# Graph layer: normalised rows gathered, summed per destination, MLP, residual

A Trainium2 kernel in raw Bass, and a series of changes to it. Each change is traced through the code, then its result is given.

Seven groups of node rows are centred by matmuls against `centring`, squared on the scalar engine, scaled and clipped at zero on the Vector engine into `h_a`, and stored to `h_table` by the sync queue. The edges then run as 124 chunks of 1664, in 31 turns of four slots: GpSimd gathers source rows, while some tiles are picked by the tensor engine through key comparisons made mostly on the scalar engine. The Vector engine reduces each chunk but the last two, the tensor engine scatters every chunk into a 64-column window, and `accumulate` adds the window into `agg`, whose lower 64 partitions also receive the turned node rows. A two-layer network with a residual turns parts of `agg` into the output. Every engine runs its own program, and counting semaphores such as `meta_loaded`, `odd_half_zeroed`, `parted` and `accumulated` order them.

## The inputs

The reference program's inputs, by name, type and shape:

~~~text
x: float32 [6250, 64]
src: int32 [206250]
dst: int32 [206250]
edge_attr_64: float32 [206250, 64]
L0_gnn_W1: float32 [64, 64]
L0_gnn_b1: float32 [64]
L0_gnn_W2: float32 [64, 64]
L0_gnn_b2: float32 [64]
~~~

## The kernel

This version passes the check below. Parts that the changes do not touch are left out, as marked.

~~~python
from contextlib import ExitStack
import numpy as np
import concourse.bass as bass
from concourse import mybir
from concourse.alu_op_type import AluOpType as ALU
ACT = mybir.ActivationFunctionType
F32 = mybir.dt.float32
I32 = mybir.dt.int32
U8 = mybir.dt.uint8
AX_X = mybir.AxisListType.X
P = 128
D = 64
EPS = 1e-5
ROW_BYTES = 4 * D
N_NODES = 6250
N_EDGES = 206250
NODES_PER_PART = -(-N_NODES // P)
NODES_PAD = NODES_PER_PART * P
GROUP = 7
N_GROUPS = NODES_PER_PART // GROUP
assert N_GROUPS * GROUP == NODES_PER_PART
TILES_PER_CHUNK = 13
CHUNK = TILES_PER_CHUNK * P
N_CHUNKS = -(-N_EDGES // CHUNK)
EDGES_PAD = N_CHUNKS * CHUNK
SLOTS = 4
PAIR = 2
PAIRS = SLOTS // PAIR
TURNS = N_CHUNKS // SLOTS
assert TURNS * SLOTS == N_CHUNKS
MARGIN = 8
WIN = 64
AGG_COLS = MARGIN + NODES_PAD + WIN
BLOCK = 64
ENDS = 2
SEGMENT_STEPS = 3
N_BLOCKS = NODES_PAD // BLOCK
BANK = 512
TURN_ROWS = (4, GROUP - 4)
TURNS_BESIDE = ((0, 1), (2, 3), (4, 5), (6,))
FIRST_HALF = 4
NEAR_CHUNKS, FAR_CHUNKS = slice(0, 3 * SLOTS), slice(3 * SLOTS, N_CHUNKS)
PART = 192
FIRST_PART_TURN = 2
LOOP_PARTS = TURNS - FIRST_PART_TURN
LOOP_NODES = LOOP_PARTS * PART
LAST_NODES = 6048
END_PARTS = ((LOOP_NODES, LAST_NODES), (LAST_NODES, NODES_PAD))
END_COLS = NODES_PAD - LOOP_NODES
PENULT, LAST = LOOP_PARTS, LOOP_PARTS + 1
N_PARTS = LOOP_PARTS + len(END_PARTS)
PARTS = [(k * PART, (k + 1) * PART) for k in range(LOOP_PARTS)] + list(END_PARTS)
LAST_CHUNK = -(-LAST_NODES * N_EDGES // (N_NODES * CHUNK)) + 1
assert LOOP_NODES < LAST_NODES and N_CHUNKS - SLOTS < LAST_CHUNK < N_CHUNKS
WEIGHT_LOADS = 9
PE_MAX = 4
END_LATE = 3
END_EARLY = TILES_PER_CHUNK - END_LATE
CHUNKS_FREE = 2
CANDS_FREE = CHUNKS_FREE * PE_MAX
CAND = GROUP
ROWS_AT = (28, 16)
ROWS_A_LOAD = 16
ROW_TILES = (TURNS - 1) * PAIRS * sum(ROWS_AT) // P
def row_chunk(k):
    half = -(-P * (k + 1) // sum(ROWS_AT)) - 1
    return half // PAIRS + 1, half % PAIRS * PAIR + (k + 1) % PAIR
ROW_CHUNKS = [row_chunk(k) for k in range(ROW_TILES)]
PE_SPARED = ROW_CHUNKS[2::5]
assert (TURNS - 1, SLOTS - 1) not in ROW_CHUNKS and len(set(ROW_CHUNKS)) == ROW_TILES
assert len(PE_SPARED) % PE_MAX == 0
KEY_BLOCKS = N_GROUPS
KEYS_BEHIND = 1
POOL_LOW = 3
NEAR_GROUPS = sum(len(g) for g in TURNS_BESIDE[:3])
PAIRED = -(-GROUP // 2)
CAND_BANKS = 4
F16 = mybir.dt.float16
BF16 = mybir.dt.bfloat16
SCALE = 2048.0
assert D ** 0.5 * SCALE < 65504
ROUND = 1.5 * 2.0 ** 23
def pe_tiles(t, u):
    return PE_MAX - int((t, u) in PE_SPARED) if (t, u) != (0, 0) else 0
def row_tiles(t, u):
    return int((t, u) in ROW_CHUNKS)
def pool_tiles(t, u):
    return TILES_PER_CHUNK - pe_tiles(t, u) - row_tiles(t, u)
def pe_before(t, u, i=0):
    return sum(pe_tiles(c // SLOTS, c % SLOTS) for c in range(t * SLOTS + u)) + i
def pool_through(t, u):
    return sum(pool_tiles(k, u) for k in range(t + 1))
def rows_through(t, u):
    return P * (sum(k <= t for k, slot in ROW_CHUNKS if slot == u))
# ... lines 95 to 98 left out
def cand_bank(t, u, i):
    return pe_before(t, u, i) % CAND_BANKS
def bank_uses_before(t, u, i):
    before = pe_before(t, u, i)
    return before - CAND_BANKS + 1 if before >= CAND_BANKS else None
def row_share(t, h, edges):
    begin = ((t - 1) * PAIRS + h) * sum(ROWS_AT) + (ROWS_AT[0] if edges else 0)
    return range(begin, min(begin + ROWS_AT[edges], P * ROW_TILES))
def x_piece(g):
    return slice(g * PAIRED * P, (g + 1) * PAIRED * P)
def build(nc, x_nodes, x_cols, x_t, src_t, src_rows, src_keys, src_cands, dst_t, base_t, edges_t, w1, b1, w2, b2, out):
    h_table = nc.dram_tensor("h_table", [NODES_PAD, D], F32, kind="Internal").ap()
    h_bytes = h_table.rearrange("n d -> (n d)").bitcast(U8)
    h_store = h_table.rearrange("(a p b) d -> p a (b d)", a=N_GROUPS, p=P)
    key_table = nc.dram_tensor("key_table", [P, P * PE_MAX], F16, kind="Internal").ap()
    with ExitStack() as ctx:
        def sb(name, shape, dt=F32):
            return ctx.enter_context(nc.sbuf_tensor(name, shape, dt))
        def sem(name):
            return ctx.enter_context(nc.semaphore(name))
        x_c = sb("x_c", [2 * D, N_GROUPS * PAIRED * P])
        h_a = sb("h_a", [P, NODES_PER_PART, D])
        centring = sb("centring", [2 * D, 2 * D])
        edge_sum = x_c[:, 0:TILES_PER_CHUNK * D].rearrange("p (r d) -> p r d", d=D)
        x_sq = sb("x_sq", [P, NODES_PER_PART, D])
        part_x = sb("part_x", [2 * D, PART // 2])
        part_z1 = sb("part_z1", [2 * D, PART // 2])
        part_out = sb("part_out", [2 * D, PART // 2])
        end_x = sb("end_x", [2 * D, END_COLS // 2])
        end_z1 = sb("end_z1", [2 * D, END_COLS // 2])
        end_out = sb("end_out", [2 * D, END_COLS // 2])
        near_sum = sb("near_sum", [P, TILES_PER_CHUNK])
# ... lines 131 to 210 left out
        ps_edge = ctx.enter_context(nc.psum_tensor("ps_edge", [P, 2 * BANK], F32))
        ps = [ctx.enter_context(nc.psum_tensor(f"ps{i}", [P, BANK], F32)) for i in range(2)] + \
            [ps_edge[:, i * BANK:(i + 1) * BANK] for i in range(2)]
        edge_near = ps_edge[:, 0:TILES_PER_CHUNK * D].rearrange("p (r d) -> p r d", d=D)
        ps_cand = [ctx.enter_context(nc.psum_tensor(f"ps_cand{i}", [P, BANK], F32)) for i in range(CAND_BANKS)]
        wide_bank = ps_cand[:CAND_BANKS - 1] + ps
        group_bank = [bank[:, 0:GROUP * D].rearrange("p (b d) -> p b d", d=D) for bank in wide_bank]
        keys_bank = ps_cand[CAND_BANKS - 1]
        x_loaded = [sem(f"x_loaded{g}") for g in range(N_GROUPS)]
        meta_loaded = sem("meta_loaded")
        keys_loaded = sem("keys_loaded")
        near_centred = sem("near_centred")
        near_squared = sem("near_squared")
        near_summed = sem("near_summed")
        near_std_ready = sem("near_std_ready")
        centring_made = sem("centring_made")
        part_loaded = sem("part_loaded")
        second_begun = sem("second_begun")
        store_begun = sem("store_begun")
        part_ends_made = sem("part_ends_made")
        weights_loaded = sem("weights_loaded")
        consts_made = sem("consts_made")
        iota_made = sem("iota_made")
        odd_half_zeroed = sem("odd_half_zeroed")
        ident_made = sem("ident_made")
        dve_step = sem("dve_step")
        centred = sem("centred")
# ... lines 238 to 300 left out
        def slot_rows(t, u):
            shift = 1 - row_tiles(t, u)
            return gath_wide[u][:, shift:shift + TILES_PER_CHUNK, :]
        def gather_rows(rows, idx, tiles, signal, released=None):
            for r in range(tiles):
                if released is not None and r in released:
                    nc.gpsimd.wait_ge(cands_ready, released[r])
                nc.gpsimd.indirect_dma_start(
                    out=rows[:, r, :], out_offset=None, in_=h_table,
                    in_offset=bass.IndirectOffsetOnAxis(ap=idx[:, r:r + 1], axis=0),
                ).then_inc(signal, 16)
        def first(t):
            return isinstance(t, int) and t == 0
        def back(t, u, n):
            turns = (n - u + SLOTS - 1) // SLOTS
            return t - turns, u - n + turns * SLOTS
        def near(t, u):
            return u > 0 or not first(t)
        def iota_grid(n):
            return iota_f[:, 0:n].unsqueeze(1).to_broadcast([P, TILES_PER_CHUNK, n])
        def alone(t, u):
            return isinstance(t, int) and (t, u) == (TURNS - 1, SLOTS - 1)
        def scatter_window(t, u):
            return ps[1][:, 0:WIN] if alone(t, u) else ps[0][:, u % PAIR * WIN:(u % PAIR + 1) * WIN]
        def scatter_ends(u, bank, signal):
            for k in range(ENDS):
                last = nc.tensor.matmul(bank[k * D:(k + 1) * D, :], ends[u][:, k, :], onehot[u][:, k, :],
                                        start=True, stop=True)
            last.then_inc(signal, 1)
# ... lines 330 to 335 left out
        def turn_bank(g, k):
            return g % 2 * len(TURN_ROWS) + k
        def group_rows(g):
            return slice(g * GROUP, (g + 1) * GROUP)
        def first_layer(nodes, n, out, done):
            layer_of(agg[:, MARGIN + nodes:MARGIN + nodes + n], n, out, done)
# ... lines 342 to 346 left out
        def first_relu(out, bank, ready):
            nc.scalar.activation(out, bank, ACT.Relu, bias=b1_sb[:, 0:1]).then_inc(ready, 1)
# ... lines 349 to 353 left out
        def add_residual(out, x, bank, ready):
            nc.vector.scalar_tensor_tensor(out=out, in0=bank, scalar=b2_sb[:, 0:1], in1=x, op0=ALU.add,
                                           op1=ALU.add).then_inc(ready, 1)
        part_bank = [ps[1][:, k * (PART // 2):(k + 1) * (PART // 2)] for k in range(2)]
        def end_cols(part):
            start, stop = END_PARTS[part - LOOP_PARTS]
            return slice((start - LOOP_NODES) // 2, (stop - LOOP_NODES) // 2)
# ... lines 361 to 365 left out
                        end_bank(part, 0), done)
        block = ctx.enter_context(nc.Block())
        @block.sync
        def _(sp):
            sp.dma_start(x_c[:, x_piece(1)], x_cols[:, x_piece(1)]).then_inc(x_loaded[1], 16)
            sp.dma_start(idx_all[:, 0:SLOTS, :], src_t[:, 0:SLOTS, :]).then_inc(first_idx_loaded, 16)
            for g in range(3, N_GROUPS, 2):
                sp.dma_start(x_c[:, x_piece(g)], x_cols[:, x_piece(g)]).then_inc(x_loaded[g], 16)
            sp.dma_start(src_k[:, :], src_keys).then_inc(keys_loaded, 16)
            for h in range(PAIRS):
                sp.dma_start(edge_pair[h][:, :, :, :], edges_t[:, h * PAIR:(h + 1) * PAIR, :, :]
                             ).then_inc(edge_loaded[h], 16)
            for g in range(N_GROUPS):
                sp.wait_ge(h_ready, g + 1)
                sp.dma_start(h_store[:, g, :], h_a[:, group_rows(g), :].rearrange("p b d -> p (b d)")
                             ).then_inc(h_stored, 16)
            sp.wait_ge(keys_made, 1)
            sp.dma_start(key_table, key_h[:, :]).then_inc(keys_stored, 16)
            sp.wait_ge(keys_stored, 16)
            for h in range(1, PAIRS):
# ... lines 386 to 417 left out
            sp.dma_start(idx_all[:, SLOTS:, :], src_t[:, SLOTS:, :]).then_inc(late_idx_loaded, 16)
            sp.dma_start(row_idx[:, :], src_rows).then_inc(row_idx_loaded, 16)
            for half in range(2):
                rows = slice(half * D, (half + 1) * D)
# ... lines 422 to 425 left out
            sp.dma_start(end_x[:, :], x_t[:, LOOP_NODES // 2:]).then_inc(weights_loaded, 16)
            sp.wait_ge(row_at_made, 1)
            sp.wait_ge(h_stored, 16 * N_GROUPS)
            for t in range(1, FIRST_PART_TURN + 1):
# ... lines 430 to 469 left out
            sp.wait_ge(out_stored, 16 * N_PARTS)
        @block.gpsimd
        def _(pool):
            nc.gpsimd.iota(iota_i[:, :], [[1, P]], base=0, channel_multiplier=0).then_inc(iota_made, 1)
            nc.gpsimd.iota(iota_p[:, :], [[0, 1]], base=0, channel_multiplier=1).then_inc(iota_made, 1)
            nc.gpsimd.iota(key_iota_i[:, :], [[P, KEY_BLOCKS]], base=0, channel_multiplier=1).then_inc(iota_made, 1)
            part_ends = part_ends_i[:, :].rearrange("p (t u) -> p t u", u=SLOTS)
            nc.gpsimd.iota(part_ends[:, :, 0:1], [[PART, TURNS], [0, 1]], base=-PART, channel_multiplier=0
                           ).then_inc(part_ends_made, 1)
            nc.gpsimd.iota(part_ends[:, :, 1:SLOTS], [[PART, TURNS], [0, SLOTS - 1]], base=0, channel_multiplier=0
                           ).then_inc(part_ends_made, 1)
            def gather_first():
                for r in range(TILES_PER_CHUNK):
                    nc.gpsimd.indirect_dma_start(
                        out=slot_rows(0, 0)[:, r, :], out_offset=None, in_=x_nodes,
                        in_offset=bass.IndirectOffsetOnAxis(ap=idx_all[:, 0, r:r + 1], axis=0),
                    ).then_inc(gathered[0], 16)
            def gather_chunk(t, u):
                if (t, u) == (1, 0):
                    pool.wait_ge(late_idx_loaded, 16)
                pool.wait_ge(summed, t * SLOTS + (u + 1))
                n, m, k = pool_tiles(t, u), pe_tiles(t, u), row_tiles(t, u)
                released = {i * n // m: pe_before(t, u, i) + 1 for i in range(m)}
                if not alone(t, u):
                    gather_rows(slot_rows(t, u)[:, k:, :], idx_all[:, t * SLOTS + u, k:], n, gathered[u], released)
                    return
                early = n - END_LATE
                gather_rows(slot_rows(t, u)[:, m:, :], idx_all[:, t * SLOTS + u, m:], early, gathered[u],
                            {r: count for r, count in released.items() if r < early})
                gather_rows(slot_rows(t, u)[:, END_EARLY:, :], idx_all[:, t * SLOTS + u, END_EARLY:], END_LATE, gathered_late,
                            {r - early: count for r, count in released.items() if r >= early})
            pool.sem_inc(summed, SLOTS)
            pool.sem_inc(cands_ready, CANDS_FREE)
            pool.wait_ge(first_idx_loaded, 16)
            gather_first()
            pool.wait_ge(h_stored, 16 * N_GROUPS)
            for t in range(TURNS):
                for u in range(SLOTS):
                    if (t, u) != (0, 0):
                        gather_chunk(t, u)
            pool.wait_ge(flag_ready, 1)
            flag = pool.value_load(outside_i[0:1, 0:1], min_val=0, max_val=P)
            with pool.If(flag > 0):
                with pool.Fori(0, N_CHUNKS) as c:
                    pool.wait_ge(g_free, c + 1)
                    pool.wait_ge(g_idx_loaded, c * 16 + 16)
                    pool.sem_inc(slot_taken, 1)
                    gather_rows(gath[0], idx_again, TILES_PER_CHUNK, g_gathered)
        @block.scalar
        def _(act):
            for g in range(0, N_GROUPS, 2):
                act.dma_start(x_c[:, x_piece(g)], x_cols[:, x_piece(g)]).then_inc(x_loaded[g], 16)
            act.dma_start(dst_i[:, :, :], dst_t).then_inc(meta_loaded, 16)
            act.dma_start(base_i[:, :], base_t.partition_broadcast(P)).then_inc(meta_loaded, 16)
            act.dma_start(src_c[:, :, :], src_cands).then_inc(meta_loaded, 16)
            act.wait_ge(consts_made, 1)
            nc.scalar.activation(root_seen[:, :], eps_col[:, :], ACT.Sqrt)
            def square(g):
                act.wait_ge(centred, g + 1)
                nc.scalar.activation(x_sq[:, group_rows(g), :], group_bank[g], ACT.Square
                                     ).then_inc(squared, 1)
            def deviation(groups):
                j = slice(groups[0] * GROUP, (groups[-1] + 1) * GROUP)
                act.wait_ge(summed_sq, groups[-1] + 1)
                nc.scalar.activation(row_std[:, j], row_ssq[:, j], ACT.Sqrt, bias=eps_col[:, 0:1],
                                     scale=1.0 / D).then_inc(std_ready, 1)
            for g in range(FIRST_HALF + 1):
                square(g)
            deviation(range(FIRST_HALF))
            for g in range(FIRST_HALF + 1, N_GROUPS):
                square(g)
            deviation(range(FIRST_HALF, N_GROUPS))
            def spread_keys():
                act.wait_ge(keys_spread, 1)
                nc.scalar.activation(key[1], keys_bank[:, 0:P * PE_MAX], ACT.Copy).then_inc(key_loaded[0], 16)
            for g in range(N_GROUPS):
                act.wait_ge(h_ready, g + 1)
                nc.scalar.activation(table_hi[:, g, :, :], h_a[:, group_rows(g), :].rearrange("p b d -> p d b"),
                                     ACT.Copy, scale=SCALE).then_inc(table_hi_made, 1)
                if g == KEYS_BEHIND:
                    spread_keys()
            def zero_odd_half():
                act.wait_ge(ident_made, 1)
                nc.scalar.activation(agg[D:2 * D, :], iota_f[D:2 * D, 0:1].to_broadcast([D, AGG_COLS]), ACT.Copy,
                                     scale=0.0).then_inc(odd_half_zeroed, 1)
            agg_rows = agg[0:D, MARGIN:MARGIN + NODES_PAD].rearrange("d (a p b) -> d a b p", a=N_GROUPS, b=GROUP)
            def copy_turned(g):
                for k, n in enumerate(TURN_ROWS):
                    b = sum(TURN_ROWS[:k])
                    act.wait_ge(turned, g * len(TURN_ROWS) + k + 1)
                    nc.scalar.activation(agg_rows[:, g, b:b + n, :],
                                         ps[turn_bank(g, k)][0:D, 0:n * P].rearrange("d (b p) -> d b p", p=P),
                                         ACT.Copy).then_inc(turned_copied, 1)
            def copy_edges(t, u):
                if u % PAIR == 0 or first(t):
                    act.wait_ge(edge_loaded[u // PAIR], t * 16 + 16)
                nc.scalar.activation(edge_near, edge[u], ACT.Copy).then_inc(edge_copied, 1)
            def key_differences(t, u):
                n = pe_tiles(t, u) * P
                if u % PAIR == 0 or first(t):
                    act.wait_ge(key_loaded[u // PAIR], t * 16 + 16)
                if u >= 2 or not first(t):
                    act.wait_ge(cands_ready, pe_before(*back(t, u, 1)) + CANDS_FREE)
                for a in range(KEY_BLOCKS):
                    last = nc.scalar.activation(keyhot[u % 2][:, a, 0:n], key[u][:, P * PE_MAX - n:], ACT.Abs,
                                                bias=key_bias[:, a:a + 1])
                last.then_inc(key_distances, 1)
            def key_hots(t, u):
                n = pe_tiles(t, u) * P
                act.wait_ge(key_distances, t * SLOTS + u - 1)
                nc.scalar.activation(keyhot[u % 2][:, :, 0:n], keyhot[u % 2][:, :, 0:n], ACT.Relu,
                                     bias=hot_bias[:, 0:1], scale=-1.0 / SCALE).then_inc(act_hots, 1)
            def compare_keys(t, u):
                key_differences(t, u)
                key_hots(t, u)
            def copy_next(t, u):
                act.wait_ge(parted, t * SLOTS + u)
                copy_edges(t, u)
            def near_square():
                act.wait_ge(near_centred, 1)
                nc.scalar.activation(msg, slot_rows(0, 0), ACT.Square).then_inc(near_squared, 1)
            def near_deviation():
                act.wait_ge(near_summed, 1)
                nc.scalar.activation(near_std[:, :], near_ssq[:, :], ACT.Sqrt, bias=eps_col[:, 0:1], scale=1.0 / D
                                     ).then_inc(near_std_ready, 1)
            act.sem_inc(act_hots, 2)
            act.wait_ge(key_bias_made, 1)
            for g in TURNS_BESIDE[0]:
                copy_turned(g)
            compare_keys(0, 2)
            near_square()
            near_deviation()
            for g in TURNS_BESIDE[1]:
                copy_turned(g)
            compare_keys(0, 3)
            for g in TURNS_BESIDE[2]:
                copy_turned(g)
            act.wait_ge(turned_copied, NEAR_GROUPS * len(TURN_ROWS))
            copy_edges(0, 1)
            compare_keys(1, 0)
            for g in TURNS_BESIDE[3]:
                copy_turned(g)
            copy_next(0, 2)
            zero_odd_half()
            for u in range(1, SLOTS):
                copy_next(*back(1, u, 2))
                compare_keys(1, u)
            act.wait_ge(weights_loaded, 16 * WEIGHT_LOADS)
            for t in range(FIRST_PART_TURN, TURNS):
                for u in range(SLOTS):
                    if u == SLOTS - 1:
                        act.wait_ge(layer1_done, t - (FIRST_PART_TURN - 1))
                        first_relu(part_z1[:, :], part_bank[0], z1_ready)
                    copy_next(*back(t, u, 2))
                    compare_keys(t, u)
            copy_next(TURNS - 1, SLOTS - 2)
            act.wait_ge(layer1_done, PENULT + 1)
# ... lines 627 to 641 left out
                act.wait_ge(again_layer1, LAST + 1)
                first_relu(end_z1[:, end_cols(LAST)], end_bank(LAST, 0), again_z1)
        @block.vector
        def _(dve):
            steps = [0]
            def then(ins):
                steps[0] += 1
                ins.then_inc(dve_step, 1)
                dve.wait_ge(dve_step, steps[0])
            nc.vector.memset(ones_col[:, :], 1.0)
            nc.vector.memset(hot_bias[:, :], 1.0 / SCALE)
            nc.vector.memset(eps_col[:, :], EPS).then_inc(consts_made, 1)
            dve.wait_ge(iota_made, 3)
            nc.vector.tensor_copy(key_iota[:, :], key_iota_i[:, :])
            nc.vector.tensor_scalar(key_bias[:, :], key_iota_i[:, :], -1.0, None, ALU.mult).then_inc(key_bias_made, 1)
            nc.vector.tensor_copy(iota_pf[:, :], iota_p[:, :])
            then(nc.vector.tensor_copy(iota_f[:, :], iota_i[:, :]))
            nc.vector.tensor_scalar(ident[:, :], iota_f[:, :], iota_pf[:, 0:1], None,
                                    ALU.is_equal).then_inc(ident_made, 1)
            dve.wait_ge(ident_made, 1)
            for half in (slice(0, D), slice(D, 2 * D)):
                nc.vector.memset(centring[half, D - half.start:2 * D - half.start], 0.0).then_inc(centring_made, 1)
                nc.vector.tensor_scalar(centring[half, half], ident[half, half], -1.0 / D, None, ALU.add
                                        ).then_inc(centring_made, 1)
            nc.vector.tensor_scalar(row_pick[:, 1, :], iota_pf[:, 0:1].to_broadcast([P, P]), 1.0, None, ALU.is_equal
                                    ).then_inc(row_picked, 1)
            def quotient(out, steps_of, n):
                then(nc.vector.tensor_scalar(steps_of[0], n, 1.0 / CAND, -(CAND // 2) / CAND, ALU.mult, ALU.add))
                then(nc.vector.tensor_scalar(steps_of[1], steps_of[0], ROUND, None, ALU.add))
                return nc.vector.tensor_scalar(out, steps_of[1], -ROUND, None, ALU.add)
            def compare_first_keys():
                dve.wait_ge(key_loaded[0], 16)
                for a in range(KEY_BLOCKS):
                    last = nc.vector.tensor_scalar(keyhot[1][:, a, :], key[1], key_iota[:, a:a + 1], 1.0 / SCALE,
                                                   ALU.is_equal, ALU.mult)
                last.then_inc(keyhot_ready, 1)
            def square_sums(g):
                dve.wait_ge(squared, g + 1)
                nc.vector.tensor_reduce(row_ssq[:, group_rows(g)], x_sq[:, group_rows(g), :], AX_X,
                                        ALU.add).then_inc(summed_sq, 1)
            def inverse(half, groups):
                j = slice(groups[0] * GROUP, (groups[-1] + 1) * GROUP)
                dve.wait_ge(std_ready, half + 1)
                then(nc.vector.reciprocal(row_rstd[:, j], row_std[:, j]))
            def scaled(g):
                nc.vector.scalar_tensor_tensor(
                    out=h_a[:, group_rows(g), :], in0=group_bank[g], scalar=0.0,
                    in1=row_rstd[:, group_rows(g)].unsqueeze(2).to_broadcast([P, GROUP, D]),
                    op0=ALU.max, op1=ALU.mult).then_inc(h_ready, 1)
            for g in range(FIRST_HALF + 1):
                square_sums(g)
            dve.wait_ge(keys_loaded, 16)
            quotient(key_h[:, :], quot_k, src_k[:, :]).then_inc(keys_made, 1)
            inverse(0, range(FIRST_HALF))
            for g in range(FIRST_HALF + 1, N_GROUPS):
                scaled(g - FIRST_HALF - 1)
                square_sums(g)
            for g in range(N_GROUPS - FIRST_HALF - 1, FIRST_HALF):
                scaled(g)
            inverse(1, range(FIRST_HALF, N_GROUPS))
            for g in range(FIRST_HALF, N_GROUPS):
                scaled(g)
# ... lines 704 to 711 left out
            def candidate_masks(t):
                n = SLOTS * PE_MAX
                return nc.vector.tensor_tensor(cand_mask[:, bass.ds(t * n, n), :],
                                               cand[:, bass.ds(t * SLOTS, SLOTS), :].rearrange("p c r -> p (c r)").unsqueeze(2)
                                               .to_broadcast([P, n, CAND]),
                                               iota_f[:, 0:CAND].unsqueeze(1).to_broadcast([P, n, CAND]),
                                               ALU.is_equal).then_inc(masks_made, 1)
            def candidate_numbers():
                then(nc.vector.tensor_copy(src_cf[:, :, :], src_c[:, :, :]))
                then(quotient(quot_c0[:, :, :], (quot_c0[:, :, :], quot_c1[:, :, :]), src_cf[:, :, :]))
                then(nc.vector.scalar_tensor_tensor(out=cand[:, :, :], in0=quot_c0[:, :, :], scalar=-float(CAND),
                                                    in1=src_cf[:, :, :], op0=ALU.mult, op1=ALU.add))
            def sides(chunks, k):
                r = k * (TILES_PER_CHUNK - 1)
                then(nc.vector.tensor_tensor(side[:, chunks, k, :], dst_i[:, chunks, :], dst_i[:, chunks, r:r + 1]
                                             .to_broadcast([P, chunks.stop - chunks.start, TILES_PER_CHUNK]),
                                             ALU.is_equal))
            def window_places(chunks):
                then(nc.vector.tensor_tensor(offset[:, chunks, :], dst_i[:, chunks, 0:TILES_PER_CHUNK:TILES_PER_CHUNK - 1],
                                             base_i[:, chunks].unsqueeze(2)
                                             .to_broadcast([P, chunks.stop - chunks.start, ENDS]), ALU.subtract))
                nc.vector.tensor_copy(place[:, chunks, 0], offset[:, chunks, 0])
                then(nc.vector.scalar_tensor_tensor(out=place[:, chunks, 1], in0=side[:, chunks, 0, TILES_PER_CHUNK - 1],
                                                    scalar=0.5, in1=offset[:, chunks, 1], op0=ALU.mult, op1=ALU.add))
            def covered_edges():
                then(nc.vector.tensor_tensor(stray[:, :, :], side[:, :, 0, :], side[:, :, 1, :], ALU.max))
            def least_covered():
                then(nc.vector.tensor_reduce(side_min[:, :], stray[:, :, :], mybir.AxisListType.XY, ALU.min))
            def outside_edges():
                then(nc.vector.tensor_reduce(place_max[:, :], place[:, :, :], mybir.AxisListType.XY, ALU.max))
                then(nc.vector.tensor_reduce(place_min[:, :], place[:, :, :], mybir.AxisListType.XY, ALU.min))
                then(nc.vector.tensor_copy(base_f[:, :], base_i[:, :]))
                dve.wait_ge(part_ends_made, 2)
                then(nc.vector.tensor_tensor(room[:, :], base_i[:, :], part_ends_i[:, :], ALU.subtract))
                then(nc.vector.tensor_reduce(least_room[:, :], room[:, :], AX_X, ALU.min))
# ... lines 747 to 755 left out
                nc.vector.scalar_tensor_tensor(out=outside[:, :], in0=last_base[:, :],
                                               scalar=float(LAST_NODES + MARGIN), in1=outside_1[:, :],
                                               op0=ALU.is_lt, op1=ALU.max).then_inc(outside_ready, 1)
            def begin_picks(t, u):
                if pe_before(t, u):
                    dve.wait_ge(selected, pe_before(t, u))
                if u == 0:
                    dve.wait_ge(masks_made, t + 1)
            def mask_candidates(t, u, i):
                c = t * SLOTS + u
                mask = cand_mask[:, bass.ds(c * PE_MAX + (PE_MAX - pe_tiles(t, u) + i), 1), :]
                dve.wait_ge(cands_ready, pe_before(t, u, i) + (1 + CANDS_FREE))
                nc.vector.tensor_tensor(picked[i][:, :, :],
                                        ps_cand[cand_bank(t, u, i)][:, 0:D * CAND].rearrange("p (d b) -> p d b", b=CAND),
                                        mask.to_broadcast([P, D, CAND]), ALU.mult).then_inc(masked, 1)
            def add_candidates(t, u, i):
                column = i if alone(t, u) else TILES_PER_CHUNK - pe_tiles(t, u) + i
                dve.wait_ge(masked, pe_before(t, u, i) + 1)
                nc.vector.tensor_reduce(slot_rows(t, u)[:, column, :], picked[i][:, :, :], AX_X, ALU.add).then_inc(selected, 1)
            def window_onehot(t, u):
                c = t * SLOTS + u
                if u % 2 and not first(t):
                    dve.wait_ge(scattered, c - SLOTS + 1)
                nc.vector.tensor_tensor(onehot[u][:, :, :], iota_f[:, 0:WIN].unsqueeze(1).to_broadcast([P, ENDS, WIN]),
                                        place[:, bass.ds(c, 1), :].rearrange("p c k -> p (c k)").unsqueeze(2)
                                        .to_broadcast([P, ENDS, WIN]),
                                        ALU.is_equal)
            def combine(t, u, between=None, ready=None):
                begin_picks(t, u)
                for i in range(pe_tiles(t, u)):
                    mask_candidates(t, u, i)
                    if ready is not None:
                        segment_step(i, *ready)
                    add_candidates(t, u, i)
                if between is not None:
                    dve.wait_ge(layer2_done, between - (FIRST_PART_TURN - 1))
                    dve.wait_ge(part_loaded, between * 16 - 16 * (FIRST_PART_TURN - 1))
                    add_residual(part_out[:, :], part_x[:, :], part_bank[1], out_ready)
                if ready is not None:
                    for step in range(pe_tiles(t, u), SEGMENT_STEPS):
                        segment_step(step, *ready)
                window_onehot(t, u)
# ... lines 798 to 816 left out
            def add_parts(t, u):
                dve.wait_ge(parted, t * SLOTS + u + 1)
                nc.vector.tensor_reduce(ends[u][:, :, :], parts[:, :, :, :], AX_X, ALU.add).then_inc(ends_ready, 1)
            def segment_step(step, t, u):
                if step == 0:
                    sum_edges(t, u)
                elif step == 1:
                    part_edges(t, u)
                elif step == 2:
                    add_parts(t, u)
            def end_columns(part):
                return slice(0, END_EARLY) if part == 0 else slice(END_EARLY, TILES_PER_CHUNK)
# ... lines 829 to 850 left out
            def window_base(t, u):
                return dve.value_load(base_i[0:1, bass.ds(t * SLOTS + u, 1)], min_val=0, max_val=N_NODES - 1)
            def accumulate(t, u, base=None, scattered_through=0, behind=False):
                if base is None:
                    base = window_base(t, u)
# ... lines 856 to 859 left out
                nc.vector.tensor_tensor(agg[:, window], agg[:, window],
                                        scatter_window(t, u), ALU.add).then_inc(accumulated, 1)
            def chunk(t, u, since=2, between=None, late=(6, 5)):
                if u == 0:
                    candidate_masks(t)
                if u % 2:
                    for n in late:
                        accumulate(*back(t, u, n), scattered_through=n - late[-1], behind=True)
                if since >= 1:
                    combine(*back(t, u, 1), between, back(t, u, 2) if since >= 2 else None)
            def near_centre():
                dve.wait_ge(gathered[0], 16 * TILES_PER_CHUNK)
                then(nc.vector.tensor_reduce(near_sum[:, :], slot_rows(0, 0), AX_X, ALU.add))
                then(nc.vector.tensor_scalar(near_mean[:, :], near_sum[:, :], 1.0 / D, None, ALU.mult))
                nc.vector.tensor_tensor(slot_rows(0, 0), slot_rows(0, 0),
                                        near_mean[:, :].unsqueeze(2).to_broadcast([P, TILES_PER_CHUNK, D]),
                                        ALU.subtract).then_inc(near_centred, 1)
            def near_square_sums():
                dve.wait_ge(near_squared, 1)
                nc.vector.tensor_reduce(near_ssq[:, :], msg, AX_X, ALU.add).then_inc(near_summed, 1)
            def near_scaled():
                dve.wait_ge(near_std_ready, 1)
                then(nc.vector.reciprocal(near_rstd[:, :], near_std[:, :]))
                then(nc.vector.scalar_tensor_tensor(
                    out=slot_rows(0, 0), in0=slot_rows(0, 0), scalar=0.0,
                    in1=near_rstd[:, :].unsqueeze(2).to_broadcast([P, TILES_PER_CHUNK, D]), op0=ALU.max, op1=ALU.mult))
            near_centre()
            dve.wait_ge(row_idx_loaded, 16)
            nc.vector.tensor_scalar(row_at[:, :], row_idx[:, :], float(ROW_BYTES), None, ALU.mult).then_inc(row_at_made, 1)
            dve.wait_ge(meta_loaded, 16 * 3)
            candidate_numbers()
            candidate_masks(0)
            near_square_sums()
            for k in range(ENDS):
                sides(NEAR_CHUNKS, k)
            window_places(NEAR_CHUNKS)
            near_scaled()
            combine(0, 0)
            chunk(0, 2, late=())
            chunk(0, 3, late=())
            chunk(1, 0)
            dve.wait_ge(odd_half_zeroed, 1)
            nc.vector.memset(agg[0:D, 0:MARGIN], 0.0)
            dve.wait_ge(turned_copied, N_GROUPS * len(TURN_ROWS))
            nc.vector.memset(agg[0:D, MARGIN + NODES_PAD:], 0.0).then_inc(accumulated, 1)
            for u in range(SLOTS):
                if u > 0:
                    chunk(1, u, late=(5,) if u == 1 else (6, 5))
                if u < ENDS:
                    sides(FAR_CHUNKS, u)
                if u == ENDS:
# ... lines 911 to 941 left out
            dve.wait_ge(outside_counted, 1)
            nc.vector.tensor_copy(outside_i[0:1, 0:1], ps_cand[3][0:1, BANK - 1:BANK]).then_inc(flag_ready, 1)
            accumulate(TURNS - 1, 3, bases[3])
            dve.wait_ge(accumulated, 1 + N_CHUNKS)
# ... lines 946 to 951 left out
            with dve.If(flag > 0):
                dve.wait_ge(out_stored, 16 * N_PARTS)
                nc.vector.tensor_scalar(offset[:, :, :], place[:, :, :], 0.0, None, ALU.is_ge).then_inc(g_step, 1)
                dve.wait_ge(g_step, 1)
                nc.vector.scalar_tensor_tensor(out=offset[:, :, :], in0=place[:, :, :], scalar=float(WIN),
                                               in1=offset[:, :, :], op0=ALU.is_lt, op1=ALU.mult).then_inc(g_step, 1)
                dve.wait_ge(g_step, 2)
                for k, seen in enumerate((stray, stray_lo)):
                    nc.vector.tensor_tensor(seen[:, :, :], side[:, :, k, :], offset[:, :, k].unsqueeze(2)
                                            .to_broadcast([P, N_CHUNKS, TILES_PER_CHUNK]), ALU.mult).then_inc(g_step, 1)
                dve.wait_ge(g_step, 4)
                nc.vector.tensor_tensor(stray_lo[:, :, :], stray[:, :, :], stray_lo[:, :, :], ALU.max).then_inc(g_step, 1)
                dve.wait_ge(g_step, 5)
                nc.vector.scalar_tensor_tensor(out=stray_lo[:, :, :], in0=dst_i[:, :, :], scalar=1.0,
                                               in1=stray_lo[:, :, :], op0=ALU.add, op1=ALU.mult).then_inc(g_step, 1)
                dve.wait_ge(g_step, 6)
                nc.vector.tensor_tensor(stray[:, :, :], dst_i[:, :, :], stray_lo[:, :, :], ALU.subtract).then_inc(g_step, 1)
                dve.wait_ge(g_step, 7)
                nc.vector.memset(stray_lo[:, 0, 0:1], 0.0).then_inc(g_free, 1)
                with dve.Fori(0, N_CHUNKS) as c:
# ... lines 972 to 979 left out
                    with dve.Fori(0, N_BLOCKS) as b:
# ... lines 981 to 989 left out
                        block = bass.ds(b * BLOCK + MARGIN, BLOCK)
                        nc.vector.tensor_tensor(agg[:, block], agg[:, block], ps[0][:, 0:BLOCK], ALU.add).then_inc(g_accumulated, 1)
                        dve.wait_ge(g_accumulated, done + 1)
                with dve.Fori(0, LOOP_PARTS) as k:
                    nc.vector.tensor_copy(again_nodes, agg[:, bass.ds(k * PART + MARGIN, PART)]).then_inc(again_copied, 1)
                    dve.wait_ge(again_layer2, k + 1)
                    dve.wait_ge(again_loaded, k * 16 + 16)
# ... lines 997 to 1002 left out
        def _(pe):
            def centre_group(g):
                pe.wait_ge(x_loaded[g], 16)
                for k in range(PAIRED):
                    col = g * PAIRED + k
                    last = nc.tensor.matmul(wide_bank[g][:, k * 2 * D:(k + 1) * 2 * D], x_c[:, col * P:(col + 1) * P],
                                            centring[:, :], start=True, stop=True)
                last.then_inc(centred, 1)
# ... lines 1011 to 1047 left out
            def scatter_rows(c, cols, done):
# ... lines 1049 to 1051 left out
                for r in range(cols.start, cols.stop):
                    for k in range(ENDS):
                        last = nc.tensor.matmul(bank[k * D:(k + 1) * D, :], rows_of[:, k, r, :], onehot[u][:, k, :],
                                                start=(r == 0), stop=(r == TILES_PER_CHUNK - 1))
                if cols.stop == TILES_PER_CHUNK:
                    last.then_inc(scattered, 1)
            def scatter_chunk(t, u):
                c = t * SLOTS + u
                if u % PAIR:
                    pe.wait_ge(accumulated, c + 1)
                pe.wait_ge(ends_ready, c + 1)
                scatter_ends(u, scatter_window(t, u), scattered)
            pe.wait_ge(centring_made, 4)
            for g in range(N_GROUPS):
                centre_group(g)
            pe.wait_ge(row_picked, 1)
            pe.wait_ge(keys_made, 1)
            nc.tensor.matmul(keys_bank[:, 0:P * PE_MAX], row_pick[:, 1, :], key_h[:, :], start=True, stop=True
                             ).then_inc(keys_spread, 1)
            for g in TURNS_BESIDE[0]:
                turn_h(g)
            first_candidates()
# ... lines 1074 to 1113 left out
            nc.tensor.matmul(ps_cand[3][0:1, BANK - 1:BANK], outside[:, :], ones_col[:, :], start=True,
                             stop=True).then_inc(outside_counted, 1)
            pe.wait_ge(out_ready, LOOP_PARTS)
            scatter_rows(N_CHUNKS - 1, slice(0, END_EARLY), N_CHUNKS)
# ... lines 1118 to 1144 left out
def kernel(x, src, dst, edge_attr_64, L0_gnn_W1, L0_gnn_b1, L0_gnn_W2, L0_gnn_b2):
# ... lines 1146 to 1181 left out
    args = [nc.dram_tensor(name, a.shape, mybir.dt.from_np(a.dtype), kind="ExternalInput").ap()
            for name, a in arrays.items()]
    args.append(nc.dram_tensor("out", [2 * D, NODES_PAD // 2], F32, kind="ExternalOutput").ap())
# ... lines 1185 to 1190 left out
~~~

## The check

Each version is built for the chip and then run in the instruction-level simulator with its race detector on. The run must end, and the outputs must be finite and agree with the reference within bounds. A version can fail by a data race (a PSUM bank conflict among them), a semaphore race, a deadlock, NaN or inf, wrong values, a read of memory that it has not written, or a refusal by the build. The simulator fills memory that was never written with NaN and refuses most reads of bytes that still belong to an earlier tile.

## Change 1, to the kernel above

~~~diff
--- before.py
+++ after.py
@@ -372,6 +372,10 @@
             for g in range(3, N_GROUPS, 2):
                 sp.dma_start(x_c[:, x_piece(g)], x_cols[:, x_piece(g)]).then_inc(x_loaded[g], 16)
             sp.dma_start(src_k[:, :], src_keys).then_inc(keys_loaded, 16)
+            sp.wait_ge(keys_loaded, 16)
+            sp.dma_start(src_c[:, :, :], src_cands).then_inc(meta_loaded, 16)
+            sp.dma_start(dst_i[:, :, :], dst_t).then_inc(meta_loaded, 16)
+            sp.dma_start(base_i[:, :], base_t.partition_broadcast(P)).then_inc(meta_loaded, 16)
             for h in range(PAIRS):
                 sp.dma_start(edge_pair[h][:, :, :, :], edges_t[:, h * PAIR:(h + 1) * PAIR, :, :]
                              ).then_inc(edge_loaded[h], 16)
@@ -519,9 +523,6 @@
         def _(act):
             for g in range(0, N_GROUPS, 2):
                 act.dma_start(x_c[:, x_piece(g)], x_cols[:, x_piece(g)]).then_inc(x_loaded[g], 16)
-            act.dma_start(dst_i[:, :, :], dst_t).then_inc(meta_loaded, 16)
-            act.dma_start(base_i[:, :], base_t.partition_broadcast(P)).then_inc(meta_loaded, 16)
-            act.dma_start(src_c[:, :, :], src_cands).then_inc(meta_loaded, 16)
             act.wait_ge(consts_made, 1)
             nc.scalar.activation(root_seen[:, :], eps_col[:, :], ACT.Sqrt)
             def square(g):
~~~

The loads of `src_c`, `dst_i` and `base_i` move from the scalar queue to the sync queue, behind a new wait for `keys_loaded` and ahead of the `edge_pair` loads. Two things are to be checked: whether `keys_loaded` reaches 16 without anything the sync queue issues after the new wait, and whether every reader of the three buffers is held until `meta_loaded` reaches 48.

`keys_loaded` is raised by one DMA, `sp.dma_start(src_k[:, :], src_keys)`, which stands directly ahead of the new wait on the same queue. In front of it the queue issues only the odd `x_c` pieces and the first part of `idx_all`, none behind a wait. The Trainium skill's DMA page says that a DMA's full 16 arrive once all its data has landed. The load asks for nothing from another engine, so the wait ends by itself, and the three moved loads and then the `edge_pair` loads are issued.

Each moved load adds 16 to `meta_loaded`, which makes 48, the count in `dve.wait_ge(meta_loaded, 16 * 3)`. A partial sum of three loads in flight cannot reach 48, so passing means that all three landed. `candidate_numbers` reads `src_c`, `sides`, `window_places` and the branch under `dve.If(flag > 0)` read `dst_i`, and `window_places`, `outside_edges` and `window_base` read `base_i`; all these are Vector work issued behind that wait. The buffers and their readers keep the same count, whichever queue issues the loads.

Verdict: it passes the check.

Result: the version passed the check.

## Change 2, to the kernel above

~~~diff
--- before.py
+++ after.py
@@ -596,8 +596,9 @@
             act.wait_ge(key_bias_made, 1)
             for g in TURNS_BESIDE[0]:
                 copy_turned(g)
-            compare_keys(0, 2)
+            key_differences(0, 2)
             near_square()
+            key_hots(0, 2)
             near_deviation()
             for g in TURNS_BESIDE[1]:
                 copy_turned(g)
~~~

On the scalar engine, `compare_keys(0, 2)` is split into its two halves, and `near_square()` now runs between `key_differences(0, 2)` and `key_hots(0, 2)`. Two things are to be checked: whether `near_centred` can be signalled without the `act_hots` increment that now follows `near_square()`, and whether `keyhot[0]` holds the finished differences, untouched by the write of `msg`, when `key_hots` reads it.

`near_centred` is raised by the last instruction of `near_centre()` on the Vector engine. That function waits for `gathered[0]` at 16 * 13 = 208, which `gather_first()` supplies after `first_idx_loaded`. Behind the making of constants, and apart from the engine's own `dve_step`, the printed Vector waits ahead of it are for `squared`, `keys_loaded`, `key_loaded[0]` and `std_ready`. The scalar engine's `square` and `deviation` calls raise the first and the last, its `spread_keys()` raises `key_loaded[0]`, and all of them stand before `key_differences(0, 2)`. None of these needs the `act_hots` increment, so `near_square()` is released.

`key_differences(0, 2)` writes `keyhot[0]` with seven activations, and the last raises `key_distances`. `key_hots(0, 2)` waits for 0 * 4 + 2 - 1 = 1 of it on the same strict FIFO queue, so the differences are finished. In the version it starts from, `near_square()` writes `msg` straight after `key_hots` hands `keyhot[0]` on through `act_hots`, with `near_centred` as its only wait. A `msg` sharing those bytes would already destroy hots still to be read. The buffers are therefore separate, and the new order leaves the differences intact.

Verdict: it passes the check.

Result: the version passed the check.

## Change 3, on top of change 2

This one passes the check and is taken as given; later changes start from it.

~~~diff
--- before.py
+++ after.py
@@ -74,6 +74,9 @@
 POOL_LOW = 3
 NEAR_GROUPS = sum(len(g) for g in TURNS_BESIDE[:3])
 PAIRED = -(-GROUP // 2)
+WAKES = 8
+KEYS_AFTER = 3
+DVE_ZEROS = 3000
 CAND_BANKS = 4
 F16 = mybir.dt.float16
 BF16 = mybir.dt.bfloat16
@@ -118,6 +121,7 @@
             return ctx.enter_context(nc.semaphore(name))
         x_c = sb("x_c", [2 * D, N_GROUPS * PAIRED * P])
         h_a = sb("h_a", [P, NODES_PER_PART, D])
+        wake = sb("wake", [P, BANK], F16)
         centring = sb("centring", [2 * D, 2 * D])
         edge_sum = x_c[:, 0:TILES_PER_CHUNK * D].rearrange("p (r d) -> p r d", d=D)
         x_sq = sb("x_sq", [P, NODES_PER_PART, D])
@@ -224,6 +228,7 @@
         near_summed = sem("near_summed")
         near_std_ready = sem("near_std_ready")
         centring_made = sem("centring_made")
+        wake_made = sem("wake_made")
         part_loaded = sem("part_loaded")
         second_begun = sem("second_begun")
         store_begun = sem("store_begun")
@@ -478,6 +483,8 @@
                            ).then_inc(part_ends_made, 1)
             nc.gpsimd.iota(part_ends[:, :, 1:SLOTS], [[PART, TURNS], [0, SLOTS - 1]], base=0, channel_multiplier=0
                            ).then_inc(part_ends_made, 1)
+            pool.wait_ge(part_ends_made, 2)
+            nc.gpsimd.memset(agg[D:2 * D, DVE_ZEROS:], 0.0).then_inc(odd_half_zeroed, 1)
             def gather_first():
                 for r in range(TILES_PER_CHUNK):
                     nc.gpsimd.indirect_dma_start(
@@ -548,10 +555,6 @@
                                      ACT.Copy, scale=SCALE).then_inc(table_hi_made, 1)
                 if g == KEYS_BEHIND:
                     spread_keys()
-            def zero_odd_half():
-                act.wait_ge(ident_made, 1)
-                nc.scalar.activation(agg[D:2 * D, :], iota_f[D:2 * D, 0:1].to_broadcast([D, AGG_COLS]), ACT.Copy,
-                                     scale=0.0).then_inc(odd_half_zeroed, 1)
             agg_rows = agg[0:D, MARGIN:MARGIN + NODES_PAD].rearrange("d (a p b) -> d a b p", a=N_GROUPS, b=GROUP)
             def copy_turned(g):
                 for k, n in enumerate(TURN_ROWS):
@@ -611,7 +614,6 @@
             for g in TURNS_BESIDE[3]:
                 copy_turned(g)
             copy_next(0, 2)
-            zero_odd_half()
             for u in range(1, SLOTS):
                 copy_next(*back(1, u, 2))
                 compare_keys(1, u)
@@ -649,6 +651,7 @@
                 steps[0] += 1
                 ins.then_inc(dve_step, 1)
                 dve.wait_ge(dve_step, steps[0])
+            nc.vector.memset(wake[:, :], 0.0).then_inc(wake_made, 1)
             nc.vector.memset(ones_col[:, :], 1.0)
             nc.vector.memset(hot_bias[:, :], 1.0 / SCALE)
             nc.vector.memset(eps_col[:, :], EPS).then_inc(consts_made, 1)
@@ -666,6 +669,7 @@
                                         ).then_inc(centring_made, 1)
             nc.vector.tensor_scalar(row_pick[:, 1, :], iota_pf[:, 0:1].to_broadcast([P, P]), 1.0, None, ALU.is_equal
                                     ).then_inc(row_picked, 1)
+            nc.vector.memset(agg[D:2 * D, 0:DVE_ZEROS], 0.0).then_inc(odd_half_zeroed, 1)
             def quotient(out, steps_of, n):
                 then(nc.vector.tensor_scalar(steps_of[0], n, 1.0 / CAND, -(CAND // 2) / CAND, ALU.mult, ALU.add))
                 then(nc.vector.tensor_scalar(steps_of[1], steps_of[0], ROUND, None, ALU.add))
@@ -690,9 +694,10 @@
                     in1=row_rstd[:, group_rows(g)].unsqueeze(2).to_broadcast([P, GROUP, D]),
                     op0=ALU.max, op1=ALU.mult).then_inc(h_ready, 1)
             for g in range(FIRST_HALF + 1):
+                if g == KEYS_AFTER:
+                    dve.wait_ge(keys_loaded, 16)
+                    quotient(key_h[:, :], quot_k, src_k[:, :]).then_inc(keys_made, 1)
                 square_sums(g)
-            dve.wait_ge(keys_loaded, 16)
-            quotient(key_h[:, :], quot_k, src_k[:, :]).then_inc(keys_made, 1)
             inverse(0, range(FIRST_HALF))
             for g in range(FIRST_HALF + 1, N_GROUPS):
                 scaled(g - FIRST_HALF - 1)
@@ -885,21 +890,28 @@
                     out=slot_rows(0, 0), in0=slot_rows(0, 0), scalar=0.0,
                     in1=near_rstd[:, :].unsqueeze(2).to_broadcast([P, TILES_PER_CHUNK, D]), op0=ALU.max, op1=ALU.mult))
             near_centre()
-            dve.wait_ge(row_idx_loaded, 16)
-            nc.vector.tensor_scalar(row_at[:, :], row_idx[:, :], float(ROW_BYTES), None, ALU.mult).then_inc(row_at_made, 1)
             dve.wait_ge(meta_loaded, 16 * 3)
             candidate_numbers()
             candidate_masks(0)
             near_square_sums()
+            dve.wait_ge(row_idx_loaded, 16)
+            nc.vector.tensor_scalar(row_at[:, :], row_idx[:, :], float(ROW_BYTES), None, ALU.mult).then_inc(row_at_made, 1)
             for k in range(ENDS):
                 sides(NEAR_CHUNKS, k)
             window_places(NEAR_CHUNKS)
+            begin_picks(0, 1)
+            mask_candidates(0, 1, 0)
             near_scaled()
-            combine(0, 0)
-            chunk(0, 2, late=())
+            window_onehot(0, 0)
+            for i in range(pe_tiles(0, 1)):
+                if i > 0:
+                    mask_candidates(0, 1, i)
+                segment_step(i, 0, 0)
+                add_candidates(0, 1, i)
+            window_onehot(0, 1)
             chunk(0, 3, late=())
             chunk(1, 0)
-            dve.wait_ge(odd_half_zeroed, 1)
+            dve.wait_ge(odd_half_zeroed, 2)
             nc.vector.memset(agg[0:D, 0:MARGIN], 0.0)
             dve.wait_ge(turned_copied, N_GROUPS * len(TURN_ROWS))
             nc.vector.memset(agg[0:D, MARGIN + NODES_PAD:], 0.0).then_inc(accumulated, 1)
@@ -1062,6 +1074,9 @@
                     pe.wait_ge(accumulated, c + 1)
                 pe.wait_ge(ends_ready, c + 1)
                 scatter_ends(u, scatter_window(t, u), scattered)
+            pe.wait_ge(wake_made, 1)
+            for _ in range(WAKES):
+                nc.tensor.matmul(keys_bank[:, :], wake[:, 0:P], wake[:, :], start=True, stop=True)
             pe.wait_ge(centring_made, 4)
             for g in range(N_GROUPS):
                 centre_group(g)
~~~

## Change 4, on top of change 3

~~~diff
--- before.py
+++ after.py
@@ -76,7 +76,7 @@
 PAIRED = -(-GROUP // 2)
 WAKES = 8
 KEYS_AFTER = 3
-DVE_ZEROS = 3000
+DVE_ZEROS = 4500
 CAND_BANKS = 4
 F16 = mybir.dt.float16
 BF16 = mybir.dt.bfloat16
@@ -377,6 +377,10 @@
             for g in range(3, N_GROUPS, 2):
                 sp.dma_start(x_c[:, x_piece(g)], x_cols[:, x_piece(g)]).then_inc(x_loaded[g], 16)
             sp.dma_start(src_k[:, :], src_keys).then_inc(keys_loaded, 16)
+            sp.wait_ge(keys_loaded, 16)
+            sp.dma_start(src_c[:, :, :], src_cands).then_inc(meta_loaded, 16)
+            sp.dma_start(dst_i[:, :, :], dst_t).then_inc(meta_loaded, 16)
+            sp.dma_start(base_i[:, :], base_t.partition_broadcast(P)).then_inc(meta_loaded, 16)
             for h in range(PAIRS):
                 sp.dma_start(edge_pair[h][:, :, :, :], edges_t[:, h * PAIR:(h + 1) * PAIR, :, :]
                              ).then_inc(edge_loaded[h], 16)
@@ -483,8 +487,6 @@
                            ).then_inc(part_ends_made, 1)
             nc.gpsimd.iota(part_ends[:, :, 1:SLOTS], [[PART, TURNS], [0, SLOTS - 1]], base=0, channel_multiplier=0
                            ).then_inc(part_ends_made, 1)
-            pool.wait_ge(part_ends_made, 2)
-            nc.gpsimd.memset(agg[D:2 * D, DVE_ZEROS:], 0.0).then_inc(odd_half_zeroed, 1)
             def gather_first():
                 for r in range(TILES_PER_CHUNK):
                     nc.gpsimd.indirect_dma_start(
@@ -526,9 +528,6 @@
         def _(act):
             for g in range(0, N_GROUPS, 2):
                 act.dma_start(x_c[:, x_piece(g)], x_cols[:, x_piece(g)]).then_inc(x_loaded[g], 16)
-            act.dma_start(dst_i[:, :, :], dst_t).then_inc(meta_loaded, 16)
-            act.dma_start(base_i[:, :], base_t.partition_broadcast(P)).then_inc(meta_loaded, 16)
-            act.dma_start(src_c[:, :, :], src_cands).then_inc(meta_loaded, 16)
             act.wait_ge(consts_made, 1)
             nc.scalar.activation(root_seen[:, :], eps_col[:, :], ACT.Sqrt)
             def square(g):
@@ -545,6 +544,9 @@
             deviation(range(FIRST_HALF))
             for g in range(FIRST_HALF + 1, N_GROUPS):
                 square(g)
+            act.wait_ge(ident_made, 1)
+            nc.scalar.activation(agg[D:2 * D, DVE_ZEROS:], iota_f[D:2 * D, 0:1].to_broadcast([D, AGG_COLS - DVE_ZEROS]),
+                                 ACT.Copy, scale=0.0).then_inc(odd_half_zeroed, 1)
             deviation(range(FIRST_HALF, N_GROUPS))
             def spread_keys():
                 act.wait_ge(keys_spread, 1)
~~~

The `src_c`, `dst_i` and `base_i` loads move to the sync queue behind `keys_loaded`, `DVE_ZEROS` becomes 4500, and the scalar engine, not GpSimd, zeroes the remaining columns of `agg`'s odd half. Two things are to be checked: whether `odd_half_zeroed` reaches 2 only after all of `agg[D:2 * D, :]` is zeroed, and whether the sync queue's wait leaves `meta_loaded` able to reach 48.

`agg` has 8 + 6272 + 64 = 6344 columns. The Vector memset writes 0 to 4499 of partitions 64 to 127, and the scalar activation writes `AGG_COLS - DVE_ZEROS` = 1844 columns from 4500, so each column is written once. The activation waits for `ident_made`, raised by an instruction that reads `iota_f` behind a `then`, so its input is ready; column 0 of the iota times `scale=0.0` gives zero. Each write adds 1 on completion, and `dve.wait_ge(odd_half_zeroed, 2)` needs both. The first `accumulate` stands behind that wait, and `copy_turned` writes only `agg[0:D]`.

On the sync queue the load of `src_k` is issued with no wait in front of it and raises `keys_loaded` to 16 by itself. The new `sp.wait_ge(keys_loaded, 16)` therefore ends without another engine. The loads of `src_c`, `dst_i` and `base_i` follow, 16 each, and reach the 48 that the Vector engine asks for before `candidate_numbers()`. They are issued ahead of the queue's `h_ready` waits, so no circle forms.

Verdict: it passes the check.

Result: the version passed the check.

## Change 5, on top of change 3

~~~diff
--- before.py
+++ after.py
@@ -76,7 +76,7 @@
 PAIRED = -(-GROUP // 2)
 WAKES = 8
 KEYS_AFTER = 3
-DVE_ZEROS = 3000
+DVE_ZEROS = 4500
 CAND_BANKS = 4
 F16 = mybir.dt.float16
 BF16 = mybir.dt.bfloat16
@@ -377,6 +377,10 @@
             for g in range(3, N_GROUPS, 2):
                 sp.dma_start(x_c[:, x_piece(g)], x_cols[:, x_piece(g)]).then_inc(x_loaded[g], 16)
             sp.dma_start(src_k[:, :], src_keys).then_inc(keys_loaded, 16)
+            sp.wait_ge(keys_loaded, 16)
+            sp.dma_start(src_c[:, :, :], src_cands).then_inc(meta_loaded, 16)
+            sp.dma_start(dst_i[:, :, :], dst_t).then_inc(meta_loaded, 16)
+            sp.dma_start(base_i[:, :], base_t.partition_broadcast(P)).then_inc(meta_loaded, 16)
             for h in range(PAIRS):
                 sp.dma_start(edge_pair[h][:, :, :, :], edges_t[:, h * PAIR:(h + 1) * PAIR, :, :]
                              ).then_inc(edge_loaded[h], 16)
@@ -483,8 +487,6 @@
                            ).then_inc(part_ends_made, 1)
             nc.gpsimd.iota(part_ends[:, :, 1:SLOTS], [[PART, TURNS], [0, SLOTS - 1]], base=0, channel_multiplier=0
                            ).then_inc(part_ends_made, 1)
-            pool.wait_ge(part_ends_made, 2)
-            nc.gpsimd.memset(agg[D:2 * D, DVE_ZEROS:], 0.0).then_inc(odd_half_zeroed, 1)
             def gather_first():
                 for r in range(TILES_PER_CHUNK):
                     nc.gpsimd.indirect_dma_start(
@@ -526,9 +528,6 @@
         def _(act):
             for g in range(0, N_GROUPS, 2):
                 act.dma_start(x_c[:, x_piece(g)], x_cols[:, x_piece(g)]).then_inc(x_loaded[g], 16)
-            act.dma_start(dst_i[:, :, :], dst_t).then_inc(meta_loaded, 16)
-            act.dma_start(base_i[:, :], base_t.partition_broadcast(P)).then_inc(meta_loaded, 16)
-            act.dma_start(src_c[:, :, :], src_cands).then_inc(meta_loaded, 16)
             act.wait_ge(consts_made, 1)
             nc.scalar.activation(root_seen[:, :], eps_col[:, :], ACT.Sqrt)
             def square(g):
@@ -545,6 +544,9 @@
             deviation(range(FIRST_HALF))
             for g in range(FIRST_HALF + 1, N_GROUPS):
                 square(g)
+            act.wait_ge(ident_made, 1)
+            nc.scalar.activation(agg[D:2 * D, DVE_ZEROS:], iota_f[D:2 * D, 0:1].to_broadcast([D, AGG_COLS - DVE_ZEROS]),
+                                 ACT.Copy, scale=0.0).then_inc(odd_half_zeroed, 1)
             deviation(range(FIRST_HALF, N_GROUPS))
             def spread_keys():
                 act.wait_ge(keys_spread, 1)
@@ -890,12 +892,12 @@
                     out=slot_rows(0, 0), in0=slot_rows(0, 0), scalar=0.0,
                     in1=near_rstd[:, :].unsqueeze(2).to_broadcast([P, TILES_PER_CHUNK, D]), op0=ALU.max, op1=ALU.mult))
             near_centre()
+            dve.wait_ge(row_idx_loaded, 16)
+            nc.vector.tensor_scalar(row_at[:, :], row_idx[:, :], float(ROW_BYTES), None, ALU.mult).then_inc(row_at_made, 1)
             dve.wait_ge(meta_loaded, 16 * 3)
             candidate_numbers()
             candidate_masks(0)
             near_square_sums()
-            dve.wait_ge(row_idx_loaded, 16)
-            nc.vector.tensor_scalar(row_at[:, :], row_idx[:, :], float(ROW_BYTES), None, ALU.mult).then_inc(row_at_made, 1)
             for k in range(ENDS):
                 sides(NEAR_CHUNKS, k)
             window_places(NEAR_CHUNKS)
~~~

Metadata loads move to the sync queue, the scalar engine replaces GpSimd in zeroing `agg`'s odd half from column 4500, and the Vector engine makes `row_at` straight after `near_centre()`. Two things are to be checked: whether `row_idx_loaded` can reach 16 without Vector work that follows its wait, and whether the two writes counted by `odd_half_zeroed` cover all of `agg[D:2 * D, :]`.

`row_idx_loaded` is raised by `sp.dma_start(row_idx[:, :], src_rows)`. The waits printed ahead of it on the sync queue are `keys_loaded` and `keys_stored`, both raised by that queue's own DMAs, then `h_ready` up to 7, and `keys_made`. The last two come from the Vector engine's seven `scaled` calls and its `quotient`, all placed before `near_centre()`. The moved wait thus asks for Vector work already issued; the kernel above has it at the same place and passes, so the waits in the lines left out are met as well. `row_at` is written once and raises `row_at_made` once, the count in `sp.wait_ge(row_at_made, 1)`. The metadata loads are issued ahead of the `h_ready` waits and give 3 * 16 = 48.

`agg` has 6344 columns. The Vector memset covers 0 to 4499 of its upper 64 partitions; the scalar activation covers the other 1844. Its source is column 0 of `iota_f`, finished before `ident_made`, and `scale=0.0` makes zeros. One increment comes from each completion, and the Vector engine waits for 2 before its first `accumulate`. Both halves of the range are zero when `agg` is first read.

Verdict: it passes the check.

Result: the version passed the check.

## Change 6, on top of change 3

~~~diff
--- before.py
+++ after.py
@@ -694,10 +694,9 @@
                     in1=row_rstd[:, group_rows(g)].unsqueeze(2).to_broadcast([P, GROUP, D]),
                     op0=ALU.max, op1=ALU.mult).then_inc(h_ready, 1)
             for g in range(FIRST_HALF + 1):
-                if g == KEYS_AFTER:
-                    dve.wait_ge(keys_loaded, 16)
-                    quotient(key_h[:, :], quot_k, src_k[:, :]).then_inc(keys_made, 1)
                 square_sums(g)
+            dve.wait_ge(keys_loaded, 16)
+            quotient(key_h[:, :], quot_k, src_k[:, :]).then_inc(keys_made, 1)
             inverse(0, range(FIRST_HALF))
             for g in range(FIRST_HALF + 1, N_GROUPS):
                 scaled(g - FIRST_HALF - 1)
@@ -890,6 +889,8 @@
                     out=slot_rows(0, 0), in0=slot_rows(0, 0), scalar=0.0,
                     in1=near_rstd[:, :].unsqueeze(2).to_broadcast([P, TILES_PER_CHUNK, D]), op0=ALU.max, op1=ALU.mult))
             near_centre()
+            dve.wait_ge(row_idx_loaded, 16)
+            nc.vector.tensor_scalar(row_at[:, :], row_idx[:, :], float(ROW_BYTES), None, ALU.mult).then_inc(row_at_made, 1)
             dve.wait_ge(meta_loaded, 16 * 3)
             candidate_numbers()
             candidate_masks(0)
~~~

The key `quotient` moves behind the `square_sums` loop, and a wait for `row_idx_loaded` with a write of `row_at` is added after `near_centre()`, the later such pair staying. Two things are to be checked: whether `key_h` is finished before each reader that waits on `keys_made`, and whether no write of `row_at` remains outstanding once `sp.wait_ge(row_at_made, 1)` lets its readers go.

The `quotient` now follows the five `square_sums` calls, whose `squared` counts come from scalar work fed by `centre_group`, ahead of the tensor engine's wait for `keys_made`. The instruction that writes `key_h` carries the `keys_made` increment, and the matmul and the sync store both wait for that 1. `key_h` is finished for each reader.

`row_at` is now written twice, and each write adds 1 to `row_at_made`. The first comes straight after `near_centre()`. It brings the count to 1, which passes `sp.wait_ge(row_at_made, 1)`; the next wait, `h_stored` at 16 * 7 = 112, is fed by stores that need nothing from the second write. The sync queue then begins to read `row_at`. Meanwhile the Vector engine goes through `candidate_numbers()`, `candidate_masks(0)` and `near_square_sums()`, passes `row_idx_loaded`, still at 16, and writes `row_at` again with the reads already under way.

Both writes store `row_idx` times 256, so the second changes no value; the race detector still meets a write unordered with an earlier read.

Verdict: it fails with a data race.

Result: the version failed with a data race.

~~~text
RaceCondition: Single-core race (core 0)
WRITE(row_at) without proper synchronization with prior op READ(row_at) which is SP_sequencer instruction #38, but this WRITE is only synchronized with SP_sequencer instructions through #25.
Prior Instruction I-109 :  SP TensorLoad out=[R[SP_tmp_load_row_at_93], R[SP_tmp_load_row_at_94], R[SP_tmp_load_row_at_95], R[SP_tmp_load_row_at_96], R[SP_tmp_load_row_at_97], R[SP_tmp_load_row_at_98], R[SP_tmp_load_row_at_99], R[SP_tmp_load_row_at_100], R[SP_tmp_load_row_at_101], R[SP_tmp_load_row_at_102], R[SP_tmp_load_row_at_103], R[SP_tmp_load_row_at_104], R[SP_tmp_load_row_at_105], R[SP_tmp_load_row_at_106], R[SP_tmp_load_row_at_107], R[SP_tmp_load_row_at_108]] in=[dt.int32@row_at_set:[[128, 1], [1, 16]]] 
[cut]
~~~
